# A change to a kernel

A Trainium2 kernel in raw Bass. Each change is traced through the code before it is run; then its result is given, and at the end why.

## The inputs

The reference program's inputs, by name, type and shape:

~~~text
L0_attn_x: float32 [4, 1024, 256]
L0_attn_wq: float32 [256, 256]
L0_attn_wk: float32 [256, 256]
L0_attn_wv: float32 [256, 256]
L0_attn_wo: float32 [256, 256]
L0_ffn_router_w: float32 [256, 8]
L0_ffn_router_b: float32 [8]
L0_ffn_w1: float32 [8, 256, 1024]
L0_ffn_b1: float32 [8, 1024]
L0_ffn_w2: float32 [8, 1024, 256]
L0_ffn_b2: float32 [8, 256]
L0_c: float32 [4, 256]
L0_wmod: float32 [256, 1536]
~~~

## The kernel

This version passes the check below. Parts that the changes do not touch are left out, as marked.

~~~python
from contextlib import ExitStack
import concourse.bass as bass
from concourse import mybir
ALU = mybir.AluOpType
ACT = mybir.ActivationFunctionType
AX = mybir.AxisListType
F32 = mybir.dt.float32
BF16 = mybir.dt.bfloat16
I32 = mybir.dt.int32
U32 = mybir.dt.uint32
P = 128
B, T, D = 4, 1024, 256
N = B * T
NT = T // P
NTALL = N // P
KD = D // P
NH, HD = 16, 16
HG = 4
NG = NH // HG
TOPK = 64
E, DFF, CAP = 8, 1024, 512
FO = DFF // P
CC = CAP // P
ROW = D + E
BIG = 1.0e30
TAKEN = -3.0e38
EPS = 1e-5
def build_kernel(nc, x, wq, wk, wv, wo, router_w, router_b, w1, b1, w2, b2, c, wmod, out):
    with ExitStack() as ctx:
        def sb(name, shape, dt=F32):
            return ctx.enter_context(nc.sbuf_tensor(name, shape, dt))
        def sem(name):
            return ctx.enter_context(nc.semaphore(name))
        out_rows = out.rearrange("b t d -> (b t) d")
        h_table = nc.dram_tensor("h_table", [N, ROW], F32, kind="Internal").ap()
        gb_table = nc.dram_tensor("gb_table", [B, D], F32, kind="Internal").ap()
        ps = ctx.enter_context(nc.psum_tensor("ps", [P, 8, 512], F32))
# ... lines 38 to 40 left out
        ones_f = sb("ones_f", [P, P])
# ... lines 42 to 51 left out
        bad_f = sb("bad_f", [1, 1], I32)
        probs = sb("probs", [P, NTALL, E])
# ... lines 54 to 59 stand in the diff
        wo_nat = sba("wo_nat", [P, KD, D])
        half_neg = sba("half_neg", [P, NT])
        w_t = sba("w_t", [P, KD, 3 * D])
        wo_t = sba("wo_t", [P, KD, D])
        mod_t = sba("mod_t", [P, 6, KD, B])
        mod_b = sba("mod_b", [P, 6, KD])
# ... lines 66 to 72 stand in the diff
        out_v = out.rearrange("b (n p) d -> b p n d", p=P)
        h_v = h_table.rearrange("(b n p) d -> b p n d", b=B, p=P)
        fst = ExitStack()
        def sf(name, shape, dt=F32):
            return fst.enter_context(nc.sbuf_tensor(name, shape, dt))
# ... lines 78 to 83 left out
        mv2 = sf("mv2", [P, NT, 2])
        var_e2 = sf("var_e2", [P, NT])
        rstd2 = sf("rstd2", [P, NT])
        y_mx = sf("y_mx", [P, 2, NT, 3 * NH])
        y_cnt = sf("y_cnt", [P, NT])
        y_ext = sf("y_ext", [P, 3])
        y_hi = sf("y_hi", [P, 1])
        y_lo = sf("y_lo", [P, 1])
        y_most = sf("y_most", [P, 1])
        y_abs1 = sf("y_abs", [P, 3 * NH, HD])
        y_val1 = sf("y_val", [P, 3 * NH, HD])
# ... lines 95 to 101 stand in the diff
        vv = sf("vv", [P, 2, NT, NH, HD + 1])
        k_st = sf("k_st", [P, 2, NT, HG, 2, HD])
        q_st = sf("q_st", [P, 2, NT, HG, 2, HD])
        o_tok = sf("o_tok", [P, NT, NH, HD])
# ... lines 106 to 126 left out
        n_lo = sf("n_lo", [P, 1])
        z_lo = sf("z_lo", [P, 4, HG])
        good = sf("good", [P, 5])
# ... lines 130 to 140 left out
        bc = sf("bc", [P, 2 * D])
        logit = sf("logit", [P, NT, E])
        l_max = sf("l_max", [P, NT])
# ... lines 144 to 157 left out
        f_const, f_ones = sem("f_const"), sem("f_ones")
        f_x, f_xr, f_xfree = (sem(n) for n in ("f_x", "f_xr", "f_xfree"))
        f_var, f_rstd, f_xhat, f_hT, f_yev, f_one, f_keep, f_cnt = (sem(n) for n in (
            "f_var", "f_rstd", "f_xhat", "f_hT", "f_yev", "f_one", "f_keep", "f_cnt"))
        f_full = [sem(f"f_full{i}") for i in range(3)]
        f_free = [sem(f"f_free{i}") for i in range(3)]
        f_mfull, f_mfree, f_stage = sem("f_mfull"), sem("f_mfree"), sem("f_stage")
        f_kp, f_cnr, f_uq, f_wk, f_pv, f_O, f_osb = (sem(n) for n in (
            "f_kp", "f_cnr", "f_uq", "f_wk", "f_pv", "f_O", "f_osb"))
# ... lines 167 to 172 stand in the diff
        f_pr, f_out, f_var2, f_rstd2 = (sem(n) for n in ("f_pr", "f_out", "f_var2", "f_rstd2"))
        UNITS = (((1, 128, 384), (3, 384, 128)), ((0, 0, 512),), ((2, 256, 256), (6, 768, 256)), ((4, 512, 512),),
                 ((0, 512, 512),), ((1, 512, 512),), ((2, 512, 512),), ((3, 512, 512),), ((5, 640, 384), (7, 896, 128)))
        NU = len(UNITS)
        GA = B * NG
# ... lines 178 to 186 left out
        def heads(g):
            return slice(HG * g, HG * g + HG)
        def p_of(gi, u):
            return p_buf[:, (NU * gi + u) % PB]
        def y_of(b, t):
            if b == 0 and t % 2:
                return y_abs2, y_val2, y_one2[:, :, :]
# ... lines 194 to 199 stand in the diff
        def staged(kind, n):
            if n == 0:
                return 1 + (kind[0] == "Q") + 2 * int(kind[1])
            return 2 * n + 3 + (kind[0] == "Q")
        with nc.Block() as blk:
            @blk.tensor
            def _(pe):
# ... lines 207 to 210 left out
                def m_begin(k):
                    i = m_at[k] = len(m_at)
                    if i:
                        pe.wait_ge(f_mfree, i)
                def m_drained(k):
                    pe.wait_ge(f_mfree, m_at[k] + 1)
                def turn_c():
# ... lines 218 to 222 left out
                    m.then_inc(f_mfull, 1)
# ... lines 224 to 229 left out
                def first_mod():
# ... lines 231 to 233 left out
                    mod_cols(ps[:, 7, :], 0, 2).then_inc(f_mfull, 1)
# ... lines 235 to 277 left out
                def rows(kind, n):
# ... lines 279 to 286 left out
                    m.then_inc(f_mfull, 1)
                def zero_rank(n):
# ... lines 289 to 293 left out
                    pe.matmul(o, identb[:, :], back[:, :], start=False, stop=True).then_inc(f_mfull, 1)
                def own_key(n):
# ... lines 296 to 299 left out
                    m.then_inc(f_mfull, 1)
                def lost(n):
# ... lines 302 to 307 left out
                    m.then_inc(f_mfull, 1)
                def scores(gi, u):
# ... lines 310 to 319 left out
                    lo = 0
# ... lines 321 to 393 left out
                def turn_back(gi, c):
# ... lines 395 to 398 left out
                    m.then_inc(f_mfull, 1)
                def weights_o(b):
                    m_begin(("WO", b))
                    pe.wait_ge(f_woga, b + 1)
                    for k in range(KD):
                        for h in range(KD):
                            m = pe.transpose(ps[:, 7, k * D + h * P:k * D + (h + 1) * P], wo_ga[:, h, k * P:(k + 1) * P], ident[:, :])
                    m.then_inc(f_mfull, 1)
                def spread_mod(b):
                    m_begin(("BC", b))
                    pe.matmul(ps[:, 7, :], pick_b[:, :], mod_rows[:, 0:2 * D], start=True, stop=True).then_inc(f_mfull, 1)
                def turn_o(b, half):
                    u = ("OT", b, half)
                    begin(u)
                    pe.wait_ge(f_otok, 2 * b + half + 1)
                    for t in range(4 * half, 4 * half + 4):
                        for k in range(KD):
                            m = pe.transpose(buf(u)[:, k, (t % 4) * P:(t % 4 + 1) * P],
                                             o_tok[:, t].rearrange("p h d -> p (h d)")[:, k * P:(k + 1) * P], ident[:, :])
                    m.then_inc(full_of(u)[0], 1)
                def project_o(b, half):
                    u = ("P", b, half)
                    begin(u)
                    pe.wait_ge(*free_of(("OT", b, half)))
                    m_drained(("WO", b))
                    for t in range(4 * half, 4 * half + 4):
                        for k in range(KD):
                            m = pe.matmul(buf(u)[:, (t % 4) // 2, (t % 2) * D:(t % 2 + 1) * D], o_t[:, k, t * P:(t + 1) * P],
                                          wo_t[:, k, :], start=k == 0, stop=k == KD - 1)
                    m.then_inc(full_of(u)[0], 1)
                def turn_h(b, half):
                    u = ("HT", b, half)
                    begin(u)
                    for t in range(4 * half, 4 * half + 4):
                        pe.wait_ge(f_h2, NT * b + t + 1)
# ... lines 434 to 449 stand in the diff
                turn_w(0)
# ... lines 451 to 464 left out
                for gi in range(GA):
                    b, g = divmod(gi, NG)
                    n = gi + 1
                    more, pre, post = n < GA, b + 1 < B, b > 0
# ... lines 469 to 471 left out
                    if gi:
# ... lines 473 to 478 stand in the diff
                        pv(gi - 1, 8)
# ... lines 480 to 500 left out
                    if g == 0 and post:
                        turn_o(b - 1, 0)
# ... lines 503 to 505 left out
                    pv(gi, 3)
# ... lines 507 to 515 stand in the diff
                    pv(gi, 4)
# ... lines 517 to 523 stand in the diff
                        zero_rank(n)
                    pv(gi, 5)
                    if g == 0 and pre:
# ... lines 527 to 532 stand in the diff
                    pv(gi, 6)
                    if g == 0 and post:
# ... lines 535 to 558 stand in the diff
                    if b or half:
                        sp.wait_ge(f_xfree, 2 * b + half)
                    sp.dma_start(x_in[:, :, :], x_v[b, :, 4 * half:4 * half + 4]).then_inc(f_x, 16)
                def load_res(b):
                    if b:
                        sp.wait_ge(f_hout, 16 * b)
                    sp.dma_start(xr[:, :, 0:D], x_v[b]).then_inc(f_xr, 16)
                def store(b):
                    sp.wait_ge(f_x2, b + 1)
                    sp.dma_start(out_v[b], xr[:, :, 0:D]).then_inc(f_out, 16)
                def store_h(b):
                    sp.wait_ge(f_pr, b + 1)
                    sp.dma_start(h_v[b], xr[:, :, :]).then_inc(f_hout, 16)
                sp.dma_start(c_sb, c).then_inc(s_cload, 16)
                sp.dma_start(xr[:, 0:4, 0:D], x_v[0, :, 0:4]).then_inc(f_x0[0], 16)
# ... lines 574 to 577 left out
                sp.dma_start(xr[:, 4:8, 0:D], x_v[0, :, 4:8]).then_inc(f_x0[1], 16)
# ... lines 579 to 585 stand in the diff
                load_x(1, 1)
                load_x(2, 0)
                store(0)
                load_x(2, 1)
                load_x(3, 0)
                store_h(0)
                load_res(1)
                store(1)
                load_x(3, 1)
                store_h(1)
                load_res(2)
# ... lines 597 to 607 stand in the diff
                    ts = slice(4 * half, 4 * half + 4)
# ... lines 609 to 617 stand in the diff
                    pool.wait_ge(*free_of(("Y", b, t)))
# ... lines 619 to 621 left out
                    pool.tensor_tensor(qk[:, t], y_val[:, 0:2 * NH], y_one[:, 0:2 * NH], ALU.mult)
                    pool.tensor_tensor(vv[:, b % 2, t, :, 0:HD], y_val[:, 2 * NH:3 * NH], y_one[:, 2 * NH:3 * NH], ALU.mult)
                    pool.drain().then_inc(f_keep, 1)
                pool.memset(ident[:, :], 0.0)
                pool.memset(half_neg[:, :], -0.5)
# ... lines 627 to 630 left out
                pool.memset(ones_f[:, :], 1.0)
# ... lines 632 to 662 left out
                for h in range(HG):
                    lo = 32 * h
                    pool.affine_select(part_r[:, lo + HD:lo + 32], part_r[:, lo + HD:lo + 32], [[-1, HD]],
                                       ALU.not_equal, 1.0, base=-lo, channel_multiplier=1)
                    pool.affine_select(part_r[:, lo:lo + HD], part_r[:, lo:lo + HD], [[-1, HD]],
                                       ALU.not_equal, 1.0, base=-lo - HD, channel_multiplier=1)
# ... lines 669 to 679 left out
                for b in range(B):
# ... lines 681 to 694 stand in the diff
                    act.wait_ge(*full_of(("WT", i)))
# ... lines 696 to 708 left out
                def stage_half(half):
                    act.wait_ge(f_keep, 4 * half + 4)
                    ts = slice(4 * half, 4 * half + 4)
# ... lines 712 to 740 left out
                def rows(kind, n):
                    act.wait_ge(f_mfull, m_at[kind, n] + 1)
                    lo = 512 * int(kind[1])
# ... lines 744 to 746 left out
                    act.activation(out_r, ps[:, 7, :], ACT.Relu, scale=sgn[:, :]).then_inc(f_mfree, 1)
                def exps(gi, u):
# ... lines 749 to 751 left out
                    for a in range(2):
                        w = ("S", gi, u, a)
                        act.wait_ge(*full_of(w))
                        act.activation(p_of(gi, u)[:, 2 * a:2 * a + 2, :], buf(w), ACT.Exp, scale=0.25).then_inc(free_of(w)[0], 1)
                def out_bank(gi, c):
                    i = 2 * gi + c
                    act.wait_ge(f_O, i + 1)
                    if i:
                        act.wait_ge(f_mfull, m_at["O", (i - 1) // 2, (i - 1) % 2] + 1)
                    act.activation(o_sb[:, :], ps[:, 6, :], ACT.Copy).then_inc(f_osb, 1)
                def evict_t(kind, b, half):
# ... lines 763 to 771 stand in the diff
                take_w(0)
# ... lines 773 to 788 left out
                for gi in range(GA):
                    b, g = divmod(gi, NG)
                    n = gi + 1
                    more, pre, post = n < GA, b + 1 < B, b > 0
# ... lines 793 to 822 left out
                    if g == 0 and post:
                        evict_t("OT", b - 1, 0)
# ... lines 825 to 827 left out
                    if g == 0 and post:
                        evict_t("OT", b - 1, 1)
# ... lines 830 to 839 stand in the diff
                    exps(gi, 7)
                    if tiles:
                        count_kept(b + 1, t0 + 2)
                        evict_y(b + 1, t0 + 3)
# ... lines 844 to 857 stand in the diff
                    dve.wait_ge(f_mfull, m_at[k] + 1)
                def constants():
# ... lines 860 to 866 left out
                    dve.tensor_reduce(sgn[:, :], ident[:, :].rearrange("p (h s d) -> p s h d", s=2, d=HD)[:, 0], AX.XY, ALU.add)
# ... lines 868 to 887 left out
                def take_c():
                    m_full(("C",))
                    dve.tensor_copy(c_t[:, :, :], ps[:, 7, 0:KD * B].rearrange("p (k b) -> p k b", k=KD)).then_inc(f_mfree, 1)
                    dve.drain().then_inc(f_ct, 1)
                def take_first_mod():
# ... lines 893 to 895 left out
                    dve.tensor_scalar(mod_t[:, 1, :, :].rearrange("p k b -> p (k b)"), ps[:, 7, n:2 * n], 1.0, None,
                                      ALU.add).then_inc(f_mfree, 1)
# ... lines 898 to 913 left out
                def first_half_keys():
                    dve.wait_ge(f_mfree, m_at["K0", 0] + 1)
# ... lines 916 to 929 left out
                def first_half_queries():
                    dve.wait_ge(f_mfree, m_at["Q0", 0] + 1)
# ... lines 932 to 936 left out
                def second_half_keys():
                    dve.wait_ge(f_mfree, m_at["K1", 0] + 1)
# ... lines 939 to 951 left out
                def second_half_queries():
                    dve.wait_ge(f_mfree, m_at["Q1", 0] + 1)
# ... lines 954 to 957 left out
                def norm_stats(b, half):
# ... lines 959 to 962 left out
                    ts = slice(4 * half, 4 * half + 4)
# ... lines 964 to 969 left out
                    dve.tensor_scalar(var_e[:, ts], mv[:, ts, 1], EPS, None, ALU.add).then_inc(f_var, 1)
                def normalize(b, half):
                    dve.wait_ge(f_rstd, 2 * b + half + 1)
                    for t in range(4 * half, 4 * half + 4):
                        dve.tensor_scalar(x_in[:, t % 4, :], x_in[:, t % 4, :] if b else xr[:, t, 0:D], mv[:, t, 0:1], rstd[:, t:t + 1],
                                          ALU.subtract, ALU.mult).then_inc(f_xhat, 1)
                def modulate(b, half):
# ... lines 977 to 985 left out
                    dve.nop().then_inc(f_hT, 1)
                    dve.nop().then_inc(f_xfree, 1)
# ... lines 988 to 1009 left out
                def key_counts(n):
                    kx = kd[:, n % 2, :]
                    dve.wait_ge(f_mfree, m_at["K1", n] + 1)
# ... lines 1013 to 1029 left out
                def queries(n):
                    par = n % 2
                    dve.wait_ge(f_mfree, m_at["Q1", n] + 1)
# ... lines 1033 to 1036 left out
                def zero_rank(n):
                    m_full(("G", n))
                    dve.tensor_scalar(z_rank[:, :], ps[:, 7, 0:P], 15872.0, 2.0 ** -6, ALU.add, ALU.max).then_inc(f_mfree, 1)
                    dve.drain()
                    with nc.allow_low_precision("compared with half-integers of seven bits"):
                        dve.reciprocal(wk_r[:, :], z_rank[:, :]).then_inc(f_wk, 1)
                def losers(n):
# ... lines 1044 to 1049 left out
                    m.then_inc(f_mfree, 1)
                def negatives(n):
                    m_full(("W", n))
                    dve.tensor_tensor(neg_in[:, :, :], ps[:, 7, :].rearrange("p (h t) -> p h t", h=HG),
                                      thr_w[:, :].unsqueeze(1).to_broadcast([P, HG, P]), ALU.is_ge).then_inc(f_mfree, 1)
# ... lines 1055 to 1060 left out
                def out_rows_of(gi, c):
# ... lines 1062 to 1066 left out
                    dve.tensor_tensor(o_tok[:, 4 * c:4 * c + 4, heads(gi % NG), :], o4[:, :, :, 0:HD],
                                      o_inv[:, :, :].unsqueeze(3).to_broadcast([P, 4, HG, HD]), ALU.mult).then_inc(f_mfree, 1)
                    if gi % NG == NG - 1:
                        dve.drain().then_inc(f_otok, 1)
                def gate_weights(b):
                    if b == 0:
                        dve.wait_ge(s_ld, 16 * 3)
                    dve.tensor_copy(pick_b[:, :], ident[0:B, b:b + 1].to_broadcast([B, P]))
                    for k in range(KD):
                        dve.tensor_scalar(wo_ga[:, k, :], wo_nat[:, k, :], mod_t[:, 2, k, b:b + 1], None, ALU.mult)
                    dve.drain().then_inc(f_woga, 1)
                def take_weights(b):
                    m_full(("WO", b))
                    dve.tensor_copy(wo_t[:, :, :], ps[:, 7, :].rearrange("p (k d) -> p k d", k=KD)).then_inc(f_mfree, 1)
                def take_mod(b):
                    m_full(("BC", b))
                    dve.tensor_copy(bc[:, :], ps[:, 7, :]).then_inc(f_mfree, 1)
                def residual(b, half):
                    u = ("P", b, half)
                    if half == 0 and b:
                        dve.wait_ge(f_xr, 16 * b)
                    dve.wait_ge(*full_of(u))
# ... lines 1089 to 1104 stand in the diff
                        dve.wait_ge(f_out, 16 * (b + 1))
                    ts = range(4 * half, 4 * half + 4)
                    for t in ts:
                        h = xr[:, t, 0:D]
                        dve.scalar_tensor_tensor(h, h, mv2[:, t, 0:1], bc[:, D:2 * D], ALU.subtract, ALU.mult)
                    dve.drain()
# ... lines 1111 to 1135 stand in the diff
                normalize(0, 0)
                take_first_mod()
# ... lines 1138 to 1154 left out
                for gi in range(GA):
                    b, g = divmod(gi, NG)
                    n = gi + 1
                    more, pre, post = n < GA, b + 1 < B, b > 0
                    tiles = pre and g in (1, 2)
                    t0 = 4 * (g - 1)
# ... lines 1161 to 1166 stand in the diff
                        router_constants()
                        feature_limits(0)
                        finish_mod()
                    if tiles:
# ... lines 1171 to 1177 stand in the diff
                    if more:
                        key_counts(n)
                    if g == 0 and pre:
                        normalize(b + 1, 0)
                    if tiles:
# ... lines 1183 to 1189 stand in the diff
                    if more:
                        keys(n)
                    if tiles:
                        one_feature(b + 1, t0 + 2)
# ... lines 1194 to 1199 stand in the diff
                        residual(b - 1, 0)
                    if more:
# ... lines 1202 to 1211 left out
                        losers(n)
                    if g == 0 and post:
# ... lines 1214 to 1248 stand in the diff
            return gen.enter_context(nc.sbuf_tensor("gen_" + name, shape, dt))
        x_in = sg("x_in", [P, NT, D])
# ... lines 1251 to 1256 left out
        y_abs = sg("y_abs", [P, 2, 3 * NH, HD])
        y_val = sg("y_val", [P, 2, 3 * NH, HD])
        y_max = sg("y_max", [P, 3 * NH])
        y_eq = sg("y_eq", [P, 3 * NH, HD], BF16)
        y_ord = sg("y_ord", [P, 3 * NH, HD], BF16)
        y_first = sg("y_first", [P, 3 * NH], BF16)
        y_one = sg("y_one", [P, 2, 3 * NH, HD], BF16)
# ... lines 1264 to 1278 left out
        o_t = sg("o_t", [P, 2, KD, P])
        x2 = sg("x2", [P, NT, D])
        bc = sg("bc", [P, 2 * D])
        h2p = sg("h2p", [P, NT, ROW])
        logit = sg("logit", [P, NT, E])
        l_max = sg("l_max", [P, NT])
        wo_ga = sg("wo_ga", [P, KD, D])
        causal = sg("causal", [P, 15 * P])
        s_causal = sem("s_causal")
        s_x, s_xr = sem("s_x"), sem("s_xr")
        s_x_free, s_xr_free = sem("s_x_free"), sem("s_xr_free")
        s_var, s_rstd = sem("s_var"), sem("s_rstd")
        s_xhat, s_xT, s_hT, s_qkv = sem("s_xhat"), sem("s_xT"), sem("s_hT"), sem("s_qkv")
        s_yev, s_one, s_keep = sem("s_yev"), sem("s_one"), sem("s_keep")
        s_stage, s_rT, s_rows, s_qt = sem("s_stage"), sem("s_rT"), sem("s_rows"), sem("s_qt")
        s_S, s_m, s_p, s_pk, s_pT, s_pts, s_O = (sem(n) for n in
                                                ("s_S", "s_m", "s_p", "s_pk", "s_pT", "s_pts", "s_O"))
        s_otok, s_oT, s_oev, s_Y, s_x2 = (sem(n) for n in ("s_otok", "s_oT", "s_oev", "s_Y", "s_x2"))
        s_woga, s_woT, s_bc = (sem(n) for n in ("s_woga", "s_woT", "s_bc"))
        s_h2, s_h2T, s_h2ev, s_log, s_lm, s_lexp = (sem(n) for n in
                                                    ("s_h2", "s_h2T", "s_h2ev", "s_log", "s_lm", "s_lexp"))
        s_pr, s_out, s_var2, s_rstd2 = (sem(n) for n in ("s_pr", "s_out", "s_var2", "s_rstd2"))
        with nc.Block() as blk:
            @blk.sync
# ... lines 1303 to 1308 stand in the diff
                        sp.wait_ge(s_xr_free, NT * b + 1)
                        sp.dma_start(x_res[:, :, :], x_v[bass.ds(b, 1)].rearrange("o p n d -> (o p) n d")).then_inc(s_xr, 16)
                        sp.wait_ge(s_x2, b + 1)
                        sp.dma_start(out_v[bass.ds(b, 1)].rearrange("o p n d -> (o p) n d"), x2[:, :, :]).then_inc(s_out, 16)
                        sp.wait_ge(s_pr, b + 1)
                        sp.dma_start(h_v[bass.ds(b, 1)].rearrange("o p n d -> (o p) n d"), h2p[:, :, :]).then_inc(s_out, 16)
                    sp.wait_ge(s_out, 32 * B)
                sp.nop()
            @blk.gpsimd
            def _(pool):
                general = pool.value_load(bad_f[0:1, 0:1])
# ... lines 1320 to 1341 left out
            def _(act):
                general = act.value_load(bad_f[0:1, 0:1])
                with act.If(general == 1):
                    with act.Fori(0, B) as b:
# ... lines 1346 to 1376 left out
                        act.activation(logit[:, :, :], logit[:, :, :], ACT.Exp).then_inc(s_lexp, 1)
                act.nop()
            @blk.tensor
            def _(pe):
                general = pe.value_load(bad_f[0:1, 0:1])
                with pe.If(general == 1):
                    with pe.Fori(0, B) as b:
# ... lines 1384 to 1434 left out
                        def turn_o(t):
                            if t == 0:
                                pe.wait_ge(s_otok, b + 2)
                            if t >= 2:
                                pe.wait_ge(s_oev, NT * b + t - 1)
                            for k in range(KD):
                                m = pe.transpose(ps[:, t % 2, k * P:(k + 1) * P],
                                                 o_tok[:, t].rearrange("p h d -> p (h d)")[:, k * P:(k + 1) * P], ident[:, :])
                            m.then_inc(s_oT, 1)
                        turn_o(0)
                        for t in range(NT):
# ... lines 1446 to 1450 left out
                            for k in range(KD):
                                m = pe.matmul(ps[:, 2 + t % 2, 0:D], o_t[:, t % 2, k, :], wo_t[:, k, :],
                                              start=k == 0, stop=k == KD - 1)
                            m.then_inc(s_Y, 1)
                        def turn_h(t):
                            pe.wait_ge(s_h2, NT * b + t + 1)
                            if t >= 2:
                                pe.wait_ge(s_h2ev, NT * b + t - 1)
                            for k in range(KD):
                                m = pe.transpose(ps[:, 4 + t % 2, k * P:(k + 1) * P], h2p[:, t, k * P:(k + 1) * P], ident[:, :])
                            m.then_inc(s_h2T, 1)
                        turn_h(0)
                        for t in range(NT):
                            if t + 1 < NT:
                                turn_h(t + 1)
                            pe.wait_ge(s_h2ev, NT * b + t + 1)
# ... lines 1467 to 1473 stand in the diff
            def _(dve):
                general = dve.value_load(bad_f[0:1, 0:1])
                with dve.If(general == 1):
# ... lines 1477 to 1480 left out
                    with dve.Fori(0, B) as b:
                        dve.tensor_copy(mod_b[:, :, :], mod_t[:, :, :, bass.ds(b, 1)].rearrange("p j k o -> p j (k o)"))
                        dve.tensor_copy(pick_b[:, :], ident[0:B, bass.ds(b, 1)].to_broadcast([B, P]))
# ... lines 1484 to 1501 left out
                        for t in range(NT):
                            dve.tensor_scalar(x_in[:, t, :], x_in[:, t, :], mv[:, t, 0:1], rstd[:, t:t + 1],
                                              ALU.subtract, ALU.mult).then_inc(s_xhat, 1)
# ... lines 1505 to 1530 left out
                        with dve.Fori(0, NG) as g:
                            gi = b * NG + g
                            hs = bass.ds(g * HG, HG)
# ... lines 1534 to 1593 left out
                        lg = ps[:, 6, 0:NT * E].rearrange("p (n e) -> p n e", e=E)
# ... lines 1595 to 1648 left out
        s_gT, s_gq, s_cnt, s_tot = sem("s_gT"), sem("s_gq"), sem("s_cnt"), sem("s_tot")
        s_held, s_off, s_sel, s_slT, s_oh, s_ids, s_idx = (sem(n) for n in (
            "s_held", "s_off", "s_sel", "s_slT", "s_oh", "s_ids", "s_idx"))
        s_b1in, s_b, s_b1T, s_b1 = sem("s_b1in"), sem("s_b"), sem("s_b1T"), sem("s_b1")
        s_w12 = [sem(f"s_w12_{i}") for i in range(WB)]
        s_g = [sem(f"s_g{e}") for e in range(E)]
        s_sc = sem("s_sc")
        s_tT, s_tt, s_L1, s_h1, s_L2, s_L2free, s_ctr = (sem(n) for n in (
            "s_tT", "s_tt", "s_L1", "s_h1", "s_L2", "s_L2free", "s_ctr"))
        L1_BANKS = (2, 3, 6)
        with nc.Block() as blk:
            @blk.sync
            def _(sp):
# ... lines 1662 to 1666 left out
                sp.dma_start(b2_sb[:, :, :].rearrange("p e d -> p (e d)"),
                             b2.rearrange("(o e) d -> o (e d)", o=1).to_broadcast([P, E * D])).then_inc(s_b, 16)
                sp.dma_start(gb_sb[:, :, :].rearrange("p b d -> p (b d)"),
                             gb_table.rearrange("(o b) d -> o (b d)", o=1).to_broadcast([P, B * D])).then_inc(s_b, 16)
# ... lines 1671 to 1676 left out
            def _(pool):
                def gather(e):
                    pool.wait_ge(s_idx, e + 1)
                    pool.tensor_tensor(stand_p[:, :], ones_f[:, 0:1], ones_f[:, 0:1], ALU.add)
# ... lines 1681 to 1684 left out
                def scatter(e):
                    if e:
                        pool.wait_ge(s_sc, 16 * CC * e)
                    for k in range(CC):
                        pool.wait_ge(s_ctr, CC * e + k + 1)
                        pool.tensor_tensor(stand_p[:, :], ones_f[:, 0:1], ones_f[:, 0:1], ALU.add)
# ... lines 1691 to 1696 stand in the diff
                    scatter(e)
# ... lines 1698 to 1928 left out
~~~

## The check

Each version is built for the chip and then run in the instruction-level simulator with its race detector on. The run must end, and the outputs must be finite and agree with the reference within bounds. A version can fail by a data race, a semaphore race, a deadlock, NaN or inf, wrong values, a read of memory that it has not written, or a refusal by the build. The simulator fills memory that was never written with NaN and refuses most reads of bytes that still belong to an earlier tile. The race detector takes semaphore waits and drains, with what follows from them, as order. Queue order serves between TensorE's matmuls and transposes, except in the row-tile case below; on another engine it does not order a compute instruction's write after an earlier compute instruction's read, whatever the distance. It also counts as data races, when nothing orders them, two engines on one PSUM bank and 32-partition quadrant, reads included; two matmuls from different row tiles of one tiling mode into one bank and quadrant; and two Pool instructions in which different Q7 cores both read or both write the same 16 partitions, the cores being counted from each operand's start partition. A wait on an engine's compute instruction covers its earlier compute instructions. Most reads of SBUF or PSUM bytes last written under another tensor's name are refused, padding included.

## Change 1, to the kernel above

~~~diff
--- before.py
+++ after.py
@@ -54,6 +54,7 @@
         ids = sb("ids", [P, E, CC], U32)
         of_b = sb("of_b", [P, E, CC, B])
         b1_t = sb("b1_t", [P, E * FO])
+        xr = sb("xr", [P, NT, ROW])
         att = ExitStack()
         def sba(name, shape, dt=F32):
             return att.enter_context(nc.sbuf_tensor(name, shape, dt))
@@ -66,7 +67,7 @@
         mod_rows = sba("mod_rows", [B, 3 * D])
         pick_b = sba("pick_b", [B, P])
         rw_sb = sba("rw_sb", [P, KD, E])
-        rb_sb = sba("rb_sb", [1, E])
+        rb_sb = sba("rb_sb", [P, E])
         s_const, s_cload, s_mload, s_wload = sem("s_const"), sem("s_cload"), sem("s_mload"), [sem(f"s_wload{i}") for i in range(3)]
         s_ld, s_tab, s_mload2 = sem("s_ld"), sem("s_tab"), sem("s_mload2")
         x_v = x.rearrange("b (n p) d -> b p n d", p=P)
@@ -95,7 +96,6 @@
         y_one1 = sf("y_one", [P, 3 * NH, HD], BF16)
         y_one2 = sf("y_one2", [P, 3 * NH, HD], BF16)
         x_in = sf("x_in", [P, 4, D])
-        xr = sf("xr", [P, NT, ROW])
         h_t = sf("h_t", [P, KD, 512])
         o_t = sf("o_t", [P, KD, T])
         qk = sf("qk", [P, NT, 2 * NH, HD])
@@ -167,6 +167,7 @@
         f_otok, f_x2, f_woga, f_h2, f_hev, f_lm, f_lexp = (sem(n) for n in (
             "f_otok", "f_x2", "f_woga", "f_h2", "f_hev", "f_lm", "f_lexp"))
         f_good, f_goods, f_flag, f_hout = (sem(n) for n in ("f_good", "f_goods", "f_flag", "f_hout"))
+        f_outl = [sem("f_outl0"), sem("f_outl1")]
         f_csig, f_ct, f_mod01, f_mraw, f_mod = (sem(n) for n in ("f_csig", "f_ct", "f_mod01", "f_mraw", "f_mod"))
         f_x0 = [sem("f_x0_0"), sem("f_x0_1")]
         f_cexp, f_wt, f_n0 = sem("f_cexp"), sem("f_wt"), sem("f_n0")
@@ -194,6 +195,13 @@
             return y_abs1[:, :, :], y_val1[:, :, :], y_one1[:, :, :]
         def h_of(b, half):
             return h_t2 if b == 0 and half else h_t[:, :, :]
+        LAST = B - 1
+        def norm_group(b):
+            return 1 if b == LAST - 1 else 3
+        def halves(b):
+            return ((0,), (1,)) if b == LAST else ((0, 1),)
+        def tiles_of(hs):
+            return range(4 * hs[0], 4 * hs[-1] + 4)
         def y_turn(b, t):
             i = NT * b + t
             return i if b else i - 1
@@ -434,16 +442,19 @@
                         for k in range(KD):
                             m = pe.transpose(buf(u)[:, k, (t % 4) * P:(t % 4 + 1) * P], xr[:, t, k * P:(k + 1) * P], ident[:, :])
                     m.then_inc(full_of(u)[0], 1)
-                def logits(b):
-                    m_begin(("L", b))
-                    for t in range(NT):
+                def logits(b, hs):
+                    m_begin(("L", b, hs))
+                    for t in tiles_of(hs):
                         if t % 4 == 0:
                             pe.wait_ge(*free_of(("HT", b, t // 4)))
                         lo = ps[:, 7, t * E:(t + 1) * E]
                         for k in range(KD):
-                            pe.matmul(lo, o_t[:, k, t * P:(t + 1) * P], rw_sb[:, k, :], start=k == 0, stop=False)
-                        m = pe.matmul(lo, ones_f[0:1, :], rb_sb[:, :], start=False, stop=True)
+                            m = pe.matmul(lo, o_t[:, k, t * P:(t + 1) * P], rw_sb[:, k, :], start=k == 0, stop=k == KD - 1)
                     m.then_inc(f_mfull, 1)
+                def flags():
+                    m_begin(("F",))
+                    pe.wait_ge(f_good, 1)
+                    pe.matmul(ps[0:1, 7, 0:5], ones_f[:, 0:1], good[:, :], start=True, stop=True).then_inc(f_mfull, 1)
                 turn_c()
                 first_mod()
                 turn_x(0, 0)
@@ -473,6 +484,8 @@
                         pv(gi - 1, 7)
                     if g == 0 and post:
                         weights_o(b - 1)
+                    if gi == GA - 1:
+                        weights_o(b)
                     scores(gi, 1)
                     chosen(gi, 0, 0)
                     if gi:
@@ -507,9 +520,11 @@
                     pv_late(gi)
                     if g == 0 and post:
                         turn_o(b - 1, 1)
+                    if gi == GA - 1:
+                        spread_mod(b)
                     if tiles:
                         project(b + 1, t0 + 2)
-                    if g == 3 and post:
+                    if post and g == norm_group(b - 1):
                         turn_h(b - 1, 0)
                     scores(gi, 6)
                     turn_back(gi, 0)
@@ -517,7 +532,7 @@
                     if g == 0 and post:
                         spread_mod(b - 1)
                         project_o(b - 1, 0)
-                    if g == 3 and post:
+                    if post and g == norm_group(b - 1):
                         turn_h(b - 1, 1)
                     scores(gi, 7)
                     if more:
@@ -527,6 +542,8 @@
                         turn_x(b + 1, 0)
                     if tiles:
                         project(b + 1, t0 + 3)
+                    if gi == GA - 1:
+                        turn_o(b, 0)
                     scores(gi, 8)
                     if more:
                         own_key(n)
@@ -535,24 +552,22 @@
                         project_o(b - 1, 1)
                     if g == 1 and pre:
                         turn_x(b + 1, 1)
-                    if g == 3 and post:
-                        logits(b - 1)
+                    if post and g == norm_group(b - 1):
+                        logits(b - 1, (0, 1))
+                    if gi == GA - 1:
+                        project_o(b, 0)
                     if more:
                         lost(n)
                 pv(GA - 1, 7)
                 pv(GA - 1, 8)
-                weights_o(B - 1)
                 turn_back(GA - 1, 1)
-                spread_mod(B - 1)
-                turn_o(B - 1, 0)
-                turn_o(B - 1, 1)
-                project_o(B - 1, 0)
-                project_o(B - 1, 1)
-                turn_h(B - 1, 0)
-                turn_h(B - 1, 1)
-                logits(B - 1)
-                pe.wait_ge(f_good, 1)
-                pe.matmul(ps[0:1, 7, 0:5], ones_f[:, 0:1], good[:, :], start=True, stop=True).then_inc(f_goods, 1)
+                turn_o(LAST, 1)
+                turn_h(LAST, 0)
+                project_o(LAST, 1)
+                logits(LAST, (0,))
+                flags()
+                turn_h(LAST, 1)
+                logits(LAST, (1,))
             @blk.sync
             def _(sp):
                 def load_x(b, half):
@@ -579,7 +594,7 @@
                 sp.dma_start(wmod_sb[:, :, 2 * D:6 * D], wm[:, :, 2 * D:6 * D]).then_inc(s_mload2, 16)
                 sp.dma_start(wo_nat[:, :, :], wo.rearrange("(k p) c -> p k c", p=P)).then_inc(s_ld, 16)
                 sp.dma_start(rw_sb[:, :, :], router_w.rearrange("(k p) e -> p k e", p=P)).then_inc(s_ld, 16)
-                sp.dma_start(rb_sb[:, :], router_b.rearrange("(o e) -> o e", o=1)).then_inc(s_ld, 16)
+                sp.dma_start(rb_sb[:, :], router_b.rearrange("(o e) -> o e", o=1).to_broadcast([P, E])).then_inc(s_ld, 16)
                 load_x(1, 0)
                 sp.wait_ge(f_mod, 1)
                 sp.dma_start(gb_table, mod_rows[:, 2 * D:3 * D]).then_inc(s_tab, 16)
@@ -597,11 +612,15 @@
                 store(2)
                 store_h(2)
                 load_res(3)
-                store(3)
-                store_h(3)
+                for half in range(2):
+                    ts = slice(4 * half, 4 * half + 4)
+                    sp.wait_ge(f_x2, LAST + half + 1)
+                    sp.dma_start(out_v[LAST][:, ts], xr[:, ts, 0:D]).then_inc(f_outl[half], 16)
+                for half in range(2):
+                    ts = slice(4 * half, 4 * half + 4)
+                    sp.wait_ge(f_pr, LAST + half + 1)
+                    sp.dma_start(h_v[LAST][:, ts], xr[:, ts, :]).then_inc(f_hout, 16)
                 sp.wait_ge(s_tab, 16)
-                sp.wait_ge(f_out, 16 * B)
-                sp.wait_ge(f_hout, 16 * B)
             @blk.gpsimd
             def _(pool):
                 def first_rstd(b, half):
@@ -609,9 +628,10 @@
                     pool.wait_ge(f_var, 2 * b + half + 1)
                     pool.tensor_tensor(rstd[:, ts], var_e[:, ts], half_neg[:, ts], ALU.pow)
                     pool.drain().then_inc(f_rstd, 1)
-                def second_rstd(b):
-                    pool.wait_ge(f_var2, b + 1)
-                    pool.tensor_tensor(rstd2[:, :], var_e2[:, :], half_neg[:, :], ALU.pow)
+                def second_rstd(b, hs):
+                    ts = slice(4 * hs[0], 4 * hs[-1] + 4)
+                    pool.wait_ge(f_var2, b + 1 + (b == LAST) * hs[-1])
+                    pool.tensor_tensor(rstd2[:, ts], var_e2[:, ts], half_neg[:, ts], ALU.pow)
                     pool.drain().then_inc(f_rstd2, 1)
                 def keep(b, t):
                     pool.wait_ge(f_one, NT * b + t + 1)
@@ -681,14 +701,15 @@
                     if b + 1 < B:
                         first_rstd(b + 1, 0)
                     if b:
-                        second_rstd(b - 1)
+                        second_rstd(b - 1, (0, 1))
                     if b + 1 < B:
                         for t in range(2):
                             keep(b + 1, t)
                         first_rstd(b + 1, 1)
                         for t in range(2, NT):
                             keep(b + 1, t)
-                second_rstd(B - 1)
+                for hs in halves(LAST):
+                    second_rstd(LAST, hs)
             @blk.scalar
             def _(act):
                 def take_w(i):
@@ -763,9 +784,10 @@
                     u = (kind, b, half)
                     act.wait_ge(*full_of(u))
                     act.activation(o_t[:, :, 512 * half:512 * half + 512], buf(u), ACT.Copy).then_inc(free_of(u)[0], 1)
-                def router_exp(b):
-                    act.wait_ge(f_lm, b + 1)
-                    act.activation(logit[:, :, :], logit[:, :, :], ACT.Exp).then_inc(f_lexp, 1)
+                def router_exp(b, hs):
+                    ts = slice(4 * hs[0], 4 * hs[-1] + 4)
+                    act.wait_ge(f_lm, b + 1 + (b == LAST) * hs[-1])
+                    act.activation(logit[:, ts, :], logit[:, ts, :], ACT.Exp).then_inc(f_lexp, 1)
                 act.wait_ge(s_cload, 16)
                 act.activation(c_sig, c_sb, ACT.Exp, scale=-1.0)
                 act.drain().then_inc(f_cexp, 1)
@@ -830,10 +852,10 @@
                     if tiles:
                         count_kept(b + 1, t0 + 1)
                         evict_y(b + 1, t0 + 2)
-                    if g == 3 and post:
+                    if post and g == norm_group(b - 1):
                         evict_t("HT", b - 1, 0)
                     exps(gi, 6)
-                    if g == 3 and post:
+                    if post and g == norm_group(b - 1):
                         evict_t("HT", b - 1, 1)
                     if g == 3 and more:
                         stage(gi + 2)
@@ -844,14 +866,15 @@
                     exps(gi, 8)
                     if tiles:
                         count_kept(b + 1, t0 + 3)
-                    if g == 3 and post:
-                        router_exp(b - 1)
+                    if post and g == norm_group(b - 1):
+                        router_exp(b - 1, (0, 1))
+                evict_t("OT", LAST, 0)
                 out_bank(GA - 1, 1)
-                evict_t("OT", B - 1, 0)
-                evict_t("OT", B - 1, 1)
-                evict_t("HT", B - 1, 0)
-                evict_t("HT", B - 1, 1)
-                router_exp(B - 1)
+                evict_t("OT", LAST, 1)
+                evict_t("HT", LAST, 0)
+                router_exp(LAST, (0,))
+                evict_t("HT", LAST, 1)
+                router_exp(LAST, (1,))
             @blk.vector
             def _(dve):
                 def m_full(k):
@@ -1089,16 +1112,29 @@
                     x4 = xr[:, 4 * half:4 * half + 4, 0:D]
                     dve.tensor_tensor(x4, buf(u).rearrange("p a (t d) -> p (a t) d", d=D), x4, ALU.add).then_inc(free_of(u)[0], 1)
                     dve.drain()
-                    if half:
+                    if half or b == LAST:
                         dve.nop().then_inc(f_x2, 1)
                     for t in range(4 * half, 4 * half + 4):
                         dve.bn_stats(st2[:, t, :], xr[:, t, 0:D])
                     dve.drain()
                     for t in range(4 * half, 4 * half + 4):
                         dve.bn_aggr(mv2[:, t, :], st2[:, t, :])
-                    if half:
+                    if half or b == LAST:
+                        ts = slice(4 * half * (b == LAST), 4 * half + 4)
                         dve.drain()
-                        dve.tensor_scalar(var_e2[:, :], mv2[:, :, 1], EPS, None, ALU.add).then_inc(f_var2, 1)
+                        dve.tensor_scalar(var_e2[:, ts], mv2[:, ts, 1], EPS, None, ALU.add).then_inc(f_var2, 1)
+                def last_center(half):
+                    dve.drain()
+                    for t in range(4):
+                        dve.scalar_tensor_tensor(x_in[:, t, :], xr[:, 4 * half + t, 0:D], mv2[:, 4 * half + t, 0:1], bc[:, D:2 * D],
+                                                 ALU.subtract, ALU.mult)
+                def last_norm(half):
+                    dve.wait_ge(f_rstd2, LAST + 1 + half)
+                    dve.wait_ge(f_outl[half], 16)
+                    dve.drain()
+                    for t in range(4 * half, 4 * half + 4):
+                        dve.scalar_tensor_tensor(xr[:, t, 0:D], x_in[:, t % 4, :], rstd2[:, t:t + 1], bc[:, 0:D],
+                                                 ALU.mult, ALU.add).then_inc(f_h2, 1)
                 def second_norm(b, half):
                     if half == 0:
                         dve.wait_ge(f_rstd2, b + 1)
@@ -1111,25 +1147,45 @@
                     for t in ts:
                         h = xr[:, t, 0:D]
                         dve.scalar_tensor_tensor(h, h, rstd2[:, t:t + 1], bc[:, 0:D], ALU.mult, ALU.add).then_inc(f_h2, 1)
-                def router_max(b):
-                    m_full(("L", b))
-                    lg = ps[:, 7, 0:NT * E].rearrange("p (n e) -> p n e", e=E)
-                    dve.tensor_reduce(l_max[:, :], lg, AX.X, ALU.max)
-                    dve.drain()
-                    dve.tensor_tensor(logit[:, :, :], lg, l_max[:, :].unsqueeze(2).to_broadcast([P, NT, E]), ALU.subtract)
+                def router_max(b, hs):
+                    m_full(("L", b, hs))
+                    ts = slice(4 * hs[0], 4 * hs[-1] + 4)
+                    n = len(tiles_of(hs))
+                    lg = ps[:, 7, ts.start * E:ts.stop * E].rearrange("p (n e) -> p n e", e=E)
+                    dve.tensor_tensor(logit[:, ts, :], lg, rb_sb[:, :].unsqueeze(1).to_broadcast([P, n, E]), ALU.add).then_inc(f_mfree, 1)
+                    dve.drain()
+                    dve.tensor_reduce(l_max[:, ts], logit[:, ts, :], AX.X, ALU.max)
+                    dve.drain()
+                    dve.tensor_tensor(logit[:, ts, :], logit[:, ts, :], l_max[:, ts].unsqueeze(2).to_broadcast([P, n, E]),
+                                      ALU.subtract)
                     dve.drain().then_inc(f_lm, 1)
-                    dve.nop().then_inc(f_mfree, 1)
-                def router_share(b):
-                    dve.wait_ge(f_lexp, b + 1)
-                    dve.tensor_reduce(l_max[:, :], logit[:, :, :], AX.X, ALU.add)
-                    dve.drain()
-                    dve.reciprocal(l_max[:, :], l_max[:, :])
-                    dve.drain()
-                    dve.tensor_tensor(xr[:, :, D:ROW], logit[:, :, :], l_max[:, :].unsqueeze(2).to_broadcast([P, NT, E]),
+                def router_share(b, hs):
+                    ts = slice(4 * hs[0], 4 * hs[-1] + 4)
+                    n = len(tiles_of(hs))
+                    dve.wait_ge(f_lexp, b + 1 + (b == LAST) * hs[-1])
+                    dve.tensor_reduce(l_max[:, ts], logit[:, ts, :], AX.X, ALU.add)
+                    dve.drain()
+                    dve.reciprocal(l_max[:, ts], l_max[:, ts])
+                    dve.drain()
+                    dve.tensor_tensor(xr[:, ts, D:ROW], logit[:, ts, :], l_max[:, ts].unsqueeze(2).to_broadcast([P, n, E]),
                                       ALU.mult)
-                    dve.drain()
-                    dve.tensor_copy(probs[:, b * NT:b * NT + NT, :], xr[:, :, D:ROW])
+                    dve.tensor_tensor(probs[:, b * NT + ts.start:b * NT + ts.stop, :], logit[:, ts, :],
+                                      l_max[:, ts].unsqueeze(2).to_broadcast([P, n, E]), ALU.mult)
                     dve.drain().then_inc(f_pr, 1)
+                def good_rows():
+                    dve.tensor_reduce(y_ext[:, 0:1], z_lo[:, :, :], AX.XY, ALU.min)
+                    dve.drain()
+                    dve.tensor_scalar(good[:, 0:1], n_lo[:, :], 0.25, None, ALU.is_ge)
+                    dve.tensor_scalar(good[:, 1:2], y_hi[:, :], 1e12, None, ALU.is_le)
+                    dve.tensor_scalar(good[:, 2:3], y_lo[:, :], 1e-12, None, ALU.is_ge)
+                    dve.tensor_scalar(good[:, 3:4], y_ext[:, 0:1], 1e-30, None, ALU.is_ge)
+                    dve.tensor_scalar(good[:, 4:5], y_most[:, :], 3.0 * NH, None, ALU.is_le)
+                    dve.drain().then_inc(f_good, 1)
+                def flag():
+                    m_full(("F",))
+                    dve.tensor_reduce(good[0:1, 0:1], ps[0:1, 7, 0:5], AX.X, ALU.add).then_inc(f_mfree, 1)
+                    dve.drain()
+                    dve.tensor_scalar(bad_f[:, :], good[0:1, 0:1], 5.0 * P, None, ALU.is_lt)
                 silu()
                 norm_stats(0, 0)
                 take_c()
@@ -1161,6 +1217,9 @@
                     if g == 0 and post:
                         gate_weights(b - 1)
                         take_weights(b - 1)
+                    if gi == GA - 1:
+                        gate_weights(b)
+                        take_weights(b)
                     mask(gi, 0, 0)
                     mask(gi, 0, 1)
                     if gi == 0:
@@ -1171,7 +1230,7 @@
                         one_feature(b + 1, t0)
                     if g == 0 and pre:
                         norm_stats(b + 1, 0)
-                    if g == 3 and post:
+                    if post and g == norm_group(b - 1):
                         second_norm(b - 1, 0)
                     if gi:
                         out_rows_of(gi - 1, 1)
@@ -1183,7 +1242,7 @@
                         one_feature(b + 1, t0 + 1)
                     mask(gi, 1, 0)
                     mask(gi, 1, 1)
-                    if g == 3 and post:
+                    if post and g == norm_group(b - 1):
                         second_norm(b - 1, 1)
                     if g == 1 and pre:
                         norm_stats(b + 1, 1)
@@ -1194,6 +1253,8 @@
                     out_rows_of(gi, 0)
                     if g == 0 and post:
                         take_mod(b - 1)
+                    if gi == GA - 1:
+                        take_mod(b)
                     if more:
                         queries(n)
                     if g == 0 and post:
@@ -1214,35 +1275,25 @@
                         residual(b - 1, 1)
                     if g == 1 and pre:
                         modulate(b + 1, 1)
-                    if g == 3 and post:
-                        router_max(b - 1)
+                    if post and g == norm_group(b - 1):
+                        router_max(b - 1, (0, 1))
                     if more:
                         negatives(n)
-                    if g == 3 and post:
-                        router_share(b - 1)
-                gate_weights(B - 1)
-                take_weights(B - 1)
+                    if post and g == norm_group(b - 1):
+                        router_share(b - 1, (0, 1))
+                residual(LAST, 0)
+                last_center(0)
                 out_rows_of(GA - 1, 1)
-                take_mod(B - 1)
-                residual(B - 1, 0)
-                residual(B - 1, 1)
-                second_norm(B - 1, 0)
-                second_norm(B - 1, 1)
-                router_max(B - 1)
-                router_share(B - 1)
-                dve.tensor_reduce(y_ext[:, 0:1], z_lo[:, :, :], AX.XY, ALU.min)
-                dve.drain()
-                dve.tensor_scalar(good[:, 0:1], n_lo[:, :], 0.25, None, ALU.is_ge)
-                dve.tensor_scalar(good[:, 1:2], y_hi[:, :], 1e12, None, ALU.is_le)
-                dve.tensor_scalar(good[:, 2:3], y_lo[:, :], 1e-12, None, ALU.is_ge)
-                dve.tensor_scalar(good[:, 3:4], y_ext[:, 0:1], 1e-30, None, ALU.is_ge)
-                dve.tensor_scalar(good[:, 4:5], y_most[:, :], 3.0 * NH, None, ALU.is_le)
-                dve.drain().then_inc(f_good, 1)
-                dve.wait_ge(f_goods, 1)
-                dve.tensor_reduce(good[0:1, 0:1], ps[0:1, 7, 0:5], AX.X, ALU.add)
-                dve.drain()
-                dve.tensor_scalar(bad_f[:, :], good[0:1, 0:1], 5.0 * P, None, ALU.is_lt)
-                dve.drain().then_inc(f_flag, 1)
+                last_norm(0)
+                good_rows()
+                residual(LAST, 1)
+                last_center(1)
+                router_max(LAST, (0,))
+                flag()
+                router_share(LAST, (0,))
+                last_norm(1)
+                router_max(LAST, (1,))
+                router_share(LAST, (1,))
         fst.close()
         gen = ExitStack()
         def sg(name, shape, dt=F32):
@@ -1303,6 +1354,10 @@
             def _(sp):
                 general = sp.value_load(bad_f[0:1, 0:1])
                 with sp.If(general == 1):
+                    sp.wait_ge(f_out, 16 * LAST)
+                    sp.wait_ge(f_outl[0], 16)
+                    sp.wait_ge(f_outl[1], 16)
+                    sp.wait_ge(f_hout, 16 * (B + 1))
                     with sp.Fori(0, B) as b:
                         sp.wait_ge(s_x_free, b + 1)
                         sp.dma_start(x_in[:, :, :], x_v[bass.ds(b, 1)].rearrange("o p n d -> (o p) n d")).then_inc(s_x, 16)
@@ -1467,7 +1522,7 @@
                             lo = ps[:, 6, t * E:(t + 1) * E]
                             for k in range(KD):
                                 pe.matmul(lo, h_t[:, t % 2, k, :], rw_sb[:, k, :], start=k == 0, stop=False)
-                            m = pe.matmul(lo, ones_f[0:1, :], rb_sb[:, :], start=False, stop=True)
+                            m = pe.matmul(lo, ones_f[0:1, :], rb_sb[0:1, :], start=False, stop=True)
                         m.then_inc(s_log, 1)
                 pe.nop()
             @blk.vector
@@ -1691,6 +1746,10 @@
                         pool.drain()
                         pool.indirect_dma_start(out_rows, bass.IndirectOffsetOnAxis(ids[:, e, k:k + 1], 0),
                                                 ctr[:, e % 2, k, :], None, compute_op=ALU.add).then_inc(s_sc, 16)
+                pool.wait_ge(f_out, 16 * LAST)
+                pool.wait_ge(f_outl[0], 16)
+                pool.wait_ge(f_outl[1], 16)
+                pool.wait_ge(f_hout, 16 * (B + 1))
                 for e in range(4):
                     gather(e)
                 for e in range(E):
~~~

### Trace

1. Hunks in order.
- `xr` moves from `sf` to `sb`, before `att`.
- `rb_sb` becomes [P, E], loaded by a broadcast DMA.
- `f_outl[0..1]` are new; helpers `LAST`, `norm_group`, `halves`, `tiles_of` are added.
- PE: `logits(b, hs)` drops the bias matmul; `flags()` takes a bank 7 turn.
- PE loop at `gi == GA - 1`: `weights_o(b)`, `spread_mod(b)`, `turn_o(b, 0)`, `project_o(b, 0)` are added. The norm group varies. The tail is reordered.
- SP: the last stores are halved and the end waits removed.
- Pool: `second_rstd(b, hs)` works per half.
- ACT: `router_exp(b, hs)` and the tail are changed.
- DVE: `residual`, `last_center`, `last_norm`, `router_max`, `router_share`, `good_rows` and `flag` are new or changed. `gate_weights`, `take_weights` and `take_mod` enter the loop at the last `gi`, and the tail is reordered.
- Second block: SP waits inside its If and `rb_sb[0:1, :]` is read. Last block: Pool waits before its gathers.

2. Space and lifetime of `xr`. It holds 8 * 264 * 4 = 8448 bytes per partition, now kept through the later blocks. Stores may still be reading it after `fst.close()`, and the wider scope keeps those bytes from being reused. The totals of the later blocks cannot be formed from the printed lines, so fit stays open.

3. Router bias. `rb_sb` is written on all 128 partitions by `to_broadcast([P, E])`; `router_max` reads it with `unsqueeze(1).to_broadcast([P, n, E])`. One input is PSUM and the other SBUF, so at most one tensor input comes from PSUM, as the Trainium skill's page on PSUM requires. The load counts in `s_ld`, and `gate_weights(0)` waits `16 * 3`, all three loads, well before. Each logits group now ends with `stop=k == KD - 1`. The numbers agree.

4. Counts on the output stores. `f_out` receives three stores, 48 = `16 * LAST`. `f_hout` receives 3 * 16 + 2 * 16 = 80 = `16 * (B + 1)`. `load_res(3)` waits 48 before the last two are issued. `f_x2`: batches 0 to 2 give 3, then the halves give 4 and 5; SP waits `LAST + half + 1` = 4, 5. `f_pr`, `f_var2` and `f_lm` follow the same arithmetic. The two last h stores share `f_hout`, but only the full sum is waited on. No intermediate value is trusted there.

5. Bank 7 protocol. `m_begin(k)` numbers each turn by its place in PE's trace, `i = m_at[k] = len(m_at)`, and executes `pe.wait_ge(f_mfree, i)`. Thus a turn starts only when every earlier turn is freed. The consumers wait `f_mfull >= m_at[k] + 1` and free with one increment. Therefore, where DVE owns two successive turns, it must take them in PE's order.

6. `WO` at gi = 15 (b = 3, g = 3). PE: `weights_o(3)` stands before `scores(gi, 1)`. It waits `f_woga` 4. DVE: `gate_weights(3)`, then `take_weights(3)`, before `mask(gi, 0, 0)` and before `out_rows_of(14, 1)`. This is the position that g = 0 has for the preceding batch. `pick_b` was last read by `spread_mod(2)`, whose result `take_mod(2)` awaited; `wo_t` was last read by `project_o(2, 1)` at gi = 12, ahead of this turn in PE's queue. No inversion is visible here, though lines 480 to 500 are left out.

7. `BC` at gi = 15. Are PE's and DVE's orders the same? PE's printed order is
`pv_late(gi)`,
`if gi == GA - 1: spread_mod(b)`,
`scores(gi, 6)`,
`turn_back(gi, 0)`.
The old g = 0 call of `spread_mod(b - 1)` stands after `turn_back(gi, 0)` and `pv(gi, 4)`; the new call stands before it. DVE's printed order is
`out_rows_of(gi, 0)`,
`if g == 0 and post: take_mod(b - 1)`,
`if gi == GA - 1: take_mod(b)`.
DVE takes O first and BC second; PE makes BC first and O second.

8. With numbers, let BC be index k. At gi = 15, `tiles` and `more` are false, `pre` is false and g is 3, so no projection, norm, zero rank or next-group turn falls between, and `("O", 15, 0)` is index k + 1. The head of `turn_back` (395 to 398) is left out, but its key exists in `m_at`: `out_bank` reads `m_at["O", (i - 1) // 2, (i - 1) % 2]` and waits `f_mfull` on it, and its end is `m.then_inc(f_mfull, 1)`. The only function printed that enters a key is `m_begin`, which carries the wait.
- PE: `spread_mod(3)` runs once f_mfree = k, and f_mfull becomes k + 1.
- PE: `turn_back(15, 0)` waits f_mfree >= k + 1.
- DVE: `out_rows_of(15, 0)` reads the turned rows and frees them by `.then_inc(f_mfree, 1)`. It must follow f_mfull = k + 2, though its opening lines (1062 to 1066) are not printed.
- DVE: the increment to k + 1 belongs to `take_mod(3)`, queued after that wait.

9. Can another engine free BC? ACT's frees on `f_mfree` shown are in `rows`, for K and Q turns of a next group, absent at gi = 15. `take_mod` is the only consumer of BC. PE also cannot pass its wait, being in order. Hence PE holds at f_mfree k + 1 and DVE at f_mfull k + 2, each needing the other. This follows on every schedule.

10. Could the missing wait in `out_rows_of` make it a race instead? At g = 0 the same function must wait for its turn to be right, and nothing printed suggests otherwise. The cycle stands as the reading supported by the printed lines.

11. The remaining places. `turn_o(3, 0)` waits `f_otok` 7, which comes from `out_rows_of(15, 0)`. The tail has PE `turn_h(LAST, 0)` waiting `f_h2` from `last_norm(0)`, which precedes `residual(LAST, 1)` on DVE. Bank 7 order in the tail is O(15, 1), L(0,), F, L(1,), and DVE takes it likewise: `out_rows_of(GA-1, 1)`, `router_max(LAST, (0,))`, `flag()`, `router_max(LAST, (1,))`. The tail order matches.

12. `last_center` writes `x_in`, whose batch 3 transposes were consumed long before. `last_norm` waits `f_outl[half]` before overwriting `xr`, so the store's read is covered. `good_rows` reads `z_lo` after the drains in `out_rows_of` and `last_norm`.

13. Weighing. The inverted order of BC and O(15, 0) in bank 7 ranks first among run faults and does not depend on timing; the only earlier possibility is a build refusal over space, whose sum cannot be formed. The forecast is that the run stops at gi = 15 with PE and DVE waiting on each other.

Verdict before the run: it deadlocks (chance of passing: 5 in 100).

### Result

The version deadlocked.

~~~text
DeadlockException: Deadlock detected!
simulate(): machine quiescent with 10 timeline(s) still parked — deadlock:
  Core 0: DVE waits for PE, PE waits for DVE.
  The program has branches, so an instruction said to be still to come may never run.
  Core 0: DVE is stuck at I-8771 (TensorTensor, kernel.py:1087): f_mfull (Sem128) is 155 and must be >= 156. PE I-5372 (Matmult, kernel.py:406) would add 1, but comes 4 instructions after I-5368, where PE is stuck; 4 more instructions would add to it.
  Core 0: PE is stuck at I-5368 (EventSemaphore, just before kernel.py:406): f_mfree (Sem129) is 154 and must be >= 155. DVE I-8774 (TensorTensor, kernel.py:1090) would add 1, but comes 3 instructions after I-8771, where DVE is stuck; 5 more instructions would add to it.
  Core 0: PL is stuck at I-5916 (TensorTensor, kernel.py:634): f_var2 (Sem163) is 3 and must be >= 4. DVE I-8793 (TensorScalarPtr, kernel.py:1125) would add 1, but comes 19 instructions after I-8771, where DVE is stuck; 1 more instruction would add to it.
  Core 0: SP is stuck at I-5587 (DMACopy, kernel.py:618): f_x2 (Sem139) is 3 and must be >= 4. DVE I-8781 (Drain, just before kernel.py:1118) would add 1, but comes 8 instructi
~~~

## Trying a fix

Step 8 found this: with k = 154, DVE needs `f_mfull` 156 but reads 155, and PE needs `f_mfree` 155 but reads 154. One shared turn order cures it; moving `take_mod(b)` ahead of `out_rows_of(gi, 0)` leaves PE's earlier `spread_mod(b)` as the change placed it.

~~~diff
--- before.py
+++ after.py
@@ -1251,9 +1251,9 @@
                     if tiles:
                         one_feature(b + 1, t0 + 2)
+                    if gi == GA - 1:
+                        take_mod(b)
                     out_rows_of(gi, 0)
                     if g == 0 and post:
                         take_mod(b - 1)
-                    if gi == GA - 1:
-                        take_mod(b)
                     if more:
                         queries(n)
~~~

DVE now finds `f_mfull` at 155, copies `bc` and raises `f_mfree` to 155, so PE can turn O(15, 0). The last readers of the old `bc` are in `second_norm(2, 1)` at gi = 13, with drains between. No tile or count changes. The new tail has not run yet; its printed turns, buffers and store counts agree, so the remaining risk is a race that the deadlock hid. Chance of passing: 84 in 100.

The patched version passed the check.

The run confirms that the patch cures the fault: both engines now take BC before O(15, 0), and the reordered tail runs to its end; no chip run was made. No wait is added and no part of the change is lost. DVE's `out_rows_of(15, 0)` now stands behind the copy into `bc`. By the printed order, moving `spread_mod(b)` behind `turn_back(gi, 0)` on PE instead would also make the two orders agree. No hunk was tested alone.

## Why change 1 failed

The rule comes from the code: `pe.wait_ge(f_mfree, i)` makes bank 7 a single in-order chain, so DVE's takes must follow PE's turns. Before the change both engines had O(15, 1) before BC in the tail, and O before BC at g = 0. A chip would hang too (not run): the Trainium skill's page on debugging hangs names unsatisfiable semaphore waits as a cause.

The trace in hindsight. The forecast was right. Steps 7 and 8 decided it, and step 4's counts for `f_x2` and `f_var2` also fit the message. Steps 8 and 10 rested on left-out lines, the heads of `turn_back` and `out_rows_of`; the stuck waits confirm both. The build was not refused, so the space doubt of step 2 closes, and the patched version shows that the reordered tail runs. Step 6's left-out lines are settled for `WO` as well, since the run got past that turn.

To carry over. When a change adds or moves a turn on a single buffer handed out in numbered order by one pair of full and free semaphores, list the turns in the producer's order and the takes in each consumer's order for the affected trip, and check that they agree.
